# A change to a kernel

A Trainium2 kernel in Tile for eight cores. Each change is traced through the code before it is run; then its result is given, and at the end why.

## The inputs

From the reference program:

~~~python
kernel_name = 'mk_seq_preln_d2_jaxref_r8_7f50ee'
~~~

The reference program's inputs, by name, type and shape, before any split over the cores:

~~~text
L0_attn_x: bfloat16 [2, 512, 256]
L0_attn_Wq: bfloat16 [256, 256]
L0_attn_bq: bfloat16 [256]
L0_attn_Wk: bfloat16 [256, 256]
L0_attn_bk: bfloat16 [256]
L0_attn_Wv: bfloat16 [256, 256]
L0_attn_bv: bfloat16 [256]
L0_attn_Wo: bfloat16 [256, 256]
L0_attn_bo: bfloat16 [256]
L0_ffn_gate_w: bfloat16 [8, 256]
L0_ffn_w_gate: bfloat16 [8, 256, 176]
L0_ffn_w_up: bfloat16 [8, 256, 176]
L0_ffn_w_down: bfloat16 [8, 176, 256]
L0_ffn_sw_gate: bfloat16 [256, 704]
L0_ffn_sw_up: bfloat16 [256, 704]
L0_ffn_sw_down: bfloat16 [704, 256]
L0_ffn_shared_gate_w: bfloat16 [256, 1]
L1_attn_Wqkv: bfloat16 [256, 768]
L1_attn_bqkv: bfloat16 [768]
L1_attn_Wout: bfloat16 [256, 256]
L1_attn_bout: bfloat16 [256]
L1_attn_slopes: bfloat16 [16]
L1_ffn_router_w: bfloat16 [256, 8]
L1_ffn_gate_w: bfloat16 [8, 256, 512]
L1_ffn_up_w: bfloat16 [8, 256, 512]
L1_ffn_down_w: bfloat16 [8, 512, 256]
~~~

## The kernel

This version passes the check below. Parts that the changes do not touch are left out, as marked.

~~~python
import concourse.bass as bass
import concourse.tile as tile
from concourse import mybir
F32 = mybir.dt.float32
F16 = mybir.dt.float16
BF = mybir.dt.bfloat16
I32 = mybir.dt.int32
U32 = mybir.dt.uint32
ACT = mybir.ActivationFunctionType
OP = mybir.AluOpType
X = mybir.AxisListType.X
GROUPS = [list(range(8))]
EPS = 1e-5
LO, HI = 1e-26, 1e37
CAP = 48
def input_shard_spec():
    return {"L0_attn_x": ("core_a", None, None)}
def kernel(tc, ins, outs):
    nc = tc.nc
    with (
        tc.sbuf_pool(name="sb", bufs=1) as sb,
        tc.sbuf_pool(name="wk", bufs=3) as wk,
        tc.psum_pool(name="ps", bufs=2) as ps,
        nc.allow_low_precision("fp16 activations"),
        nc.allow_non_contiguous_dma("small strided loads"),
    ):
        body = Body(tc, nc, sb, wk, ps, ins, outs)
        with tc.manual_schedule():
            body.run()
class Body:
    def __init__(self, tc, nc, sb, wk, ps, ins, outs):
        self.tc, self.nc, self.sb, self.wk, self.ps, self.ins, self.outs = tc, nc, sb, wk, ps, ins, outs
        self.n = 0
        self.tiles = {}
    def t(self, shape, dt, name):
        if name not in self.tiles:
            self.tiles[name] = self.sb.tile(shape, dt, name=name, tag=name)
        return self.tiles[name]
    def w(self, shape, dt, tag, bufs=None):
        self.n += 1
        return self.wk.tile(shape, dt, name=f"{tag}_{self.n}", tag=tag, bufs=bufs)
    def bank(self, shape=(128, 4, 128), dt=F32):
        self.n += 1
        return self.ps.tile(list(shape), dt, name=f"bk_{self.n}", tag="bk", bufs=4)
    def one(self, shape=(128, 512), dt=F32):
        self.n += 1
        return self.ps.tile(list(shape), dt, name=f"one_{self.n}", tag="one", bufs=2)
    def misc(self, shape=(128, 512), dt=F32):
        self.n += 1
        return self.ps.tile(list(shape), dt, name=f"misc_{self.n}", tag="misc", bufs=2)
    def memz(self, eng, t, shape_f32):
        eng.memset(t, 0.0)
    def warm(self, n, cols=512, pool=None):
        if not n:
            return
        p = (pool or self.misc)([128, 512])
        for _ in range(n):
            self.nc.tensor.matmul(p[:, 0:cols], lhsT=self.junk[:, 0:128], rhs=self.junk[:, 0:cols], start=True, stop=True)
    def ln_stat(self, px, act=False, first=False):
        nc = self.nc
        st = self.w([128, 6], F32, "bnst", 2)
        if first:
            nc.scalar.activation(out=self.acc[:], in_=px[:], func=ACT.Copy)
        nc.vector.bn_stats(out=st[:], in_=px[:])
        if not (first or act):
            nc.scalar.activation(out=self.acc[:], in_=px[:], func=ACT.Copy)
        mv = self.w([128, 2], F32, "bnmv", 2)
        nc.vector.bn_aggr(out=mv[:], in_=st[:])
        ve = self.ve = self.w([128, 1], F32, "bnve", 2)
        rs = self.w([128, 1], F32, "bnrs", 2)
        if act:
            lv = self.w([128, 1], F32, "bnlv", 2)
            nc.scalar.activation(out=lv[:], in_=mv[:, 1:2], func=ACT.Ln, bias=self.eps[:])
            nc.scalar.activation(out=rs[:], in_=lv[:], func=ACT.Exp, scale=-0.5)
            nc.scalar.activation(out=self.acc[:], in_=px[:], func=ACT.Copy)
        else:
            nc.vector.tensor_scalar_add(ve[:], mv[:, 1:2], EPS)
            nc.gpsimd.tensor_tensor(out=rs[:], in0=ve[:], in1=self.mhalf[:, 1:2], op=OP.pow)
        return mv, rs
    def ln_stat2(self, pxs, sd=None):
        nc = self.nc
        for b, p in enumerate(pxs):
            dst = self.acc[:, 128 * b:128 * b + 128]
            if b == 0:
                nc.scalar.activation(out=dst, in_=p, func=ACT.Copy)
            else:
                nc.vector.tensor_copy(out=dst, in_=p)
        st = self.w([128, 2, 6], F32, "bnst2", 2)
# ... lines 89 to 94 left out
        rs = self.w([128, 1], F32, "bnrs", 2)
        if sd is not None:
            nc.gpsimd.tensor_tensor(out=sd, in0=ve[:], in1=self.mhalf[:, 0:1], op=OP.pow)
        nc.gpsimd.tensor_tensor(out=rs[:], in0=ve[:], in1=self.mhalf[:, 1:2], op=OP.pow)
        return mv, rs
    def ln_T(self, name, mv, rs, dve=False):
# ... lines 101 to 110 left out
        for k in range(2):
            if dve:
                nc.vector.tensor_copy(out=hT[k][:], in_=pt[k][:])
            else:
                nc.scalar.activation(out=hT[k][:], in_=pt[k][:], func=ACT.Copy)
        for k in range(2):
            lT.append(self.t([128, 128], F16, f"lT{name}{k}"))
            nc.vector.tensor_tensor(out=lT[k][:], in0=pt[k][:], in1=hT[k][:], op=OP.subtract)
        return hT, lT, xn
    def router(self, n, hT, lT, wr):
        pr = self.misc([128, n])
        for i, x in enumerate((hT, lT)):
            for k in range(2):
                self.nc.tensor.matmul(pr[:], lhsT=x[k][:], rhs=wr[:, k, :], start=(i + k == 0), stop=(i + k == 2))
        return pr
    def run(self):
# ... lines 127 to 134 left out
        def load_nat(eng, k):
            wnat[k] = t([128, 2, 256], BF, "nat" + k)
            eng.dma_start(out=wnat[k][:], in_=ins["L0_attn_" + k].rearrange("(o p) c -> p o c", p=128))
# ... lines 138 to 179 left out
        nc.gpsimd.tensor_tensor(out=mask4[:], in0=mask[:, 0:4], in1=mask[:, 4:8], op=OP.add)
        mask2 = t([128, 2], F32, "mask2")
        nc.gpsimd.tensor_tensor(out=mask2[:], in0=mask4[:, 0:2], in1=mask4[:, 2:4], op=OP.add)
        nid = t([128, 128], F32, "nid")
        nc.gpsimd.tensor_scalar_mul(nid[:], id32[:], -1.0)
# ... lines 185 to 195 left out
        def stat(i):
            nc.vector.bn_stats(out=bst[:, i, :], in_=xt[:, i, :])
        def aggr(i):
            nc.vector.bn_aggr(out=bmv[:, i, :], in_=bst[:, i, :])
        def rstd(a):
            nc.vector.tensor_scalar_add(bve[:, a:a + 2], bmv[:, a:a + 2, 1], EPS)
            nc.scalar.activation(out=bve[:, a:a + 2], in_=bve[:, a:a + 2], func=ACT.Ln)
            nc.scalar.activation(out=brs[:, a:a + 2], in_=bve[:, a:a + 2], func=ACT.Exp, scale=-0.5)
        def norm(i):
            nc.vector.tensor_scalar(
                out=xh[:, i, :], in0=xt[:, i, :], scalar1=bmv[:, i, 0:1], scalar2=brs[:, i:i + 1], op0=OP.subtract, op1=OP.mult
            )
# ... lines 208 to 215 left out
        darg = t([128, 16, 64], F32, "darg")
        dmat = t([128, 16, 64], F16, "dmat")
        def dargs(q):
            nc.gpsimd.tensor_tensor(
                out=darg[:, 8 * q:8 * q + 8], in0=dif[:].unsqueeze(1).to_broadcast([128, 8, 64]),
                in1=slf[:, 8 * q:8 * q + 8].unsqueeze(2).to_broadcast([128, 8, 64]), op=OP.mult,
            )
        def dexp(q):
            nc.scalar.activation(out=dmat[:, 8 * q:8 * q + 8], in_=darg[:, 8 * q:8 * q + 8], func=ACT.Exp)
        dargs(0)
        self.warm(91, 45)
        own_pe = nc.tensor.partition_id() & 3
        def wtrans(k, pt):
            for o in range(2):
                for c in range(2):
                    nc.tensor.transpose(pt[:, c, o, :], wnat[k][:, o, c * 128:(c + 1) * 128], idb[:])
            return pt
# ... lines 233 to 235 left out
        wT["Wk"] = t([128, 2, 256], BF, "TWk")
        nc.scalar.activation(out=wT["Wk"][:], in_=ptk[:].rearrange("p c o q -> p c (o q)"), func=ACT.Copy)
        ptq = wtrans("Wq", self.one([128, 2, 2, 128], BF))
        norm(0), norm(1), norm(2), norm(3)
# ... lines 240 to 242 left out
        def xtr(i):
            for k in range(2):
                nc.tensor.transpose(pxt[i // 2][:, k, i % 2 * 128:i % 2 * 128 + 128], xh[:, i, k * 128:(k + 1) * 128], idh[:])
        xtr(0), xtr(1)
        nc.scalar.activation(out=xT[:, :, 0:256], in_=pxt[0][:], func=ACT.Copy)
        xtr(2), xtr(3)
        nc.vector.tensor_copy(out=xT[:, :, 256:512], in_=pxt[1][:])
# ... lines 250 to 263 left out
        def row(nm, off, n):
            r = t([128, n], BF, "row" + nm + str(off))
            nc.sync.dma_start(out=r[:], in_=ins[nm][off:off + n].partition_broadcast(128))
            return r
# ... lines 268 to 278 left out
        nc.gpsimd.memset(bor[:].bitcast(F32), 0.0)
        nc.sync.dma_start(out=bor[0:1, :], in_=ins["L0_attn_bo"][0:256].unsqueeze(0))
        nc.sync.dma_start(out=grow[0:8, :], in_=ins["L0_ffn_gate_w"][:, :])
        nc.sync.dma_start(out=grow[8:9, :], in_=ins["L0_ffn_shared_gate_w"].rearrange("c o -> o c"))
        nc.sync.dma_start(out=grow[9:10, :], in_=ins["L0_attn_bv"][0:256].unsqueeze(0))
        bqkv = t([128, 768], BF, "bqkv")
        nc.gpsimd.memset(bqkv[:].bitcast(F32), 0.0)
        nc.sync.dma_start(out=bqkv[3:4, :], in_=ins["L1_attn_bqkv"][0:768].unsqueeze(0))
        wqkv = t([128, 2, 768], BF, "wqkv")
        nc.sync.dma_start(out=wqkv[:], in_=ins["L1_attn_Wqkv"].rearrange("(k p) i -> p k i", p=128))
# ... lines 289 to 310 left out
        def load1(e):
            nc.sync.dma_start(out=wg1[e][:], in_=ins["L1_ffn_gate_w"][e].rearrange("(k p) i -> p k i", p=128))
            nc.sync.dma_start(out=wu1[e][:], in_=ins["L1_ffn_up_w"][e].rearrange("(k p) i -> p k i", p=128))
            nc.sync.dma_start(out=wd1[e][:], in_=ins["L1_ffn_down_w"][e].rearrange("(c p) h -> p c h", p=128))
        EARLY = 5
        for e in range(EARLY):
            load1(e)
        KT = [t([128, 2, 256], F16, f"KT{i}") for i in range(2)]
        qz = t([128, 2, 8, 128], F16, "qz")
        pqs = {}
        def kproj(g, i):
            pk = (self.one if g else self.bank)([128, 256])
            for c in range(2):
                nc.tensor.matmul(
                    pk[:], lhsT=wT["Wk"][:, c, g * 128:(g + 1) * 128], rhs=xT[:, c, i * 256:i * 256 + 256], start=(c == 0), stop=(c == 1)
                )
            return pk
        def qproj(g):
            pqs[g] = self.misc([128, 1, 128])
            for c in range(2):
                nc.tensor.matmul(
                    pqs[g][:, 0, :], lhsT=wT["Wq"][:, c, g * 128:(g + 1) * 128], rhs=xT[:, c, bass.ds(own_pe * 128, 128)],
                    start=(c == 0), stop=(c == 1),
                )
        def zq(u, a=0, b=4):
            g, o = u // 2, u % 2 * 4
            nc.vector.scalar_tensor_tensor(
                out=qz[:, g, o + a:o + b, :], in0=pqs[g][:].to_broadcast([128, b - a, 128]), scalar=bqc[:, g:g + 1],
                in1=mask[:, o + a:o + b].unsqueeze(2).to_broadcast([128, b - a, 128]), op0=OP.add, op1=OP.mult,
            )
        def vproj(a):
            pv = self.one([128, 2, 256])
            for i in (a, a + 1):
                for c in range(2):
                    nc.tensor.matmul(pv[:, i - a, :], lhsT=xT[:, c, i * 128:(i + 1) * 128], rhs=WvT[:, c, :], start=(c == 0), stop=(c == 1))
            nc.vector.tensor_copy(out=vaug[:, a:a + 2, :, 0:16], in_=pv[:].rearrange("p t (h d) -> p t h d", h=16))
        pTs = {}
        def ST(u, kc):
            st = self.bank()
            g, o = u // 2, u % 2 * 4
            nc.tensor.matmul(
                st[:].rearrange("p j i -> p (j i)"), lhsT=KT[kc // 2][:, g, kc % 2 * 128:kc % 2 * 128 + 128],
                rhs=qz[:, g, o:o + 4, :].rearrange("p j i -> p (j i)"), start=True, stop=True,
            )
            pTs[u, kc] = self.w([128, 4, 128], BF, "pT", 8)
            nc.scalar.activation(out=pTs[u, kc][:], in_=st[:], func=ACT.Exp)
        def PV(u, kc):
            for j in range(4):
                h = 4 * u + j
                nc.tensor.matmul(
                    po[:, h, :], lhsT=pTs[u, kc][:, j, :], rhs=vaug[:, kc, h, :],
                    start=(u == 0 and kc == 0 and j == 0), stop=(kc == 3), skip_group_check=True,
                )
# ... lines 364 to 367 left out
        def ctx(a, b):
            nc.vector.reciprocal(out=rec[:, a:b], in_=po[:, a:b, 16])
            nc.vector.tensor_tensor(
                out=ctxh[:, a:b, :], in0=po[:, a:b, 0:16], in1=rec[:, a:b].unsqueeze(2).to_broadcast([128, b - a, 16]), op=OP.mult
            )
        def rng(a, b, i):
            nc.vector.tensor_reduce(out=am[:, i:i + 1], in_=po[:, a:b, :], axis=mybir.AxisListType.XY, op=OP.max, apply_absolute_value=True)
            nc.vector.tensor_reduce(out=mn[:, i:i + 1], in_=po[:, a:b, 16], axis=X, op=OP.min)
# ... lines 376 to 397 left out
        kdec = t([128, 16], F32, "kdec")
        nc.gpsimd.tensor_tensor(out=kdec[:], in0=slf[:], in1=pos[:, 0:1].to_broadcast([128, 16]), op=OP.mult)
        kdecA = t([64, 16], F32, "kdecA")
        nc.gpsimd.tensor_scalar(out=pos[:, 1:2], in0=pos[:, 0:1], scalar1=64.0, scalar2=None, op0=OP.add)
        nc.gpsimd.tensor_tensor(out=kdecA[:], in0=slf[0:64], in1=pos[0:64, 1:2].to_broadcast([64, 16]), op=OP.mult)
        age = t([128, 4, 3], F32, "age")
        nc.gpsimd.iota(age[:], pattern=[[128, 4], [-128, 3]], base=-128, channel_multiplier=0, allow_small_or_imprecise_dtypes=True)
# ... lines 405 to 407 left out
        slm = t([128, 2, 8], F32, "slm")
        nc.gpsimd.tensor_tensor(out=slm[:], in0=slf[:].rearrange("p (g j) -> p g j", g=2), in1=mask[:].unsqueeze(1).to_broadcast([128, 2, 8]), op=OP.mult)
        sl4 = t([128, 2, 4], F32, "sl4")
        nc.gpsimd.tensor_tensor(out=sl4[:], in0=slm[:, :, 0:4], in1=slm[:, :, 4:8], op=OP.add)
# ... lines 412 to 416 left out
        nc.gpsimd.tensor_tensor(
            out=coef[:], in0=age[:].rearrange("p a b -> p (a b)").unsqueeze(2).to_broadcast([128, 12, 2]),
            in1=slp[:].unsqueeze(1).to_broadcast([128, 12, 2]), op=OP.mult,
        )
        bd = t([128, 2, 16], F32, "bd")
        nc.gpsimd.tensor_copy(out=bd[:], in_=mask2[:].unsqueeze(2).to_broadcast([128, 2, 16]))
        dqa = t([128, 2, 128], F32, "dqa")
        nc.gpsimd.tensor_tensor(
            out=dqa[:], in0=ineg[:].unsqueeze(1).to_broadcast([128, 2, 128]),
            in1=slp[:].unsqueeze(2).to_broadcast([128, 2, 128]), op=OP.mult,
        )
        dq = dqa
# ... lines 429 to 444 left out
        nc.gpsimd.memset(R4[:], 0.0)
        v2 = t([128, 8, 4, 16], F16, "v2")
        nc.gpsimd.memset(v2[:].rearrange("p a q d -> p (a q d)").bitcast(F32), 0.0)
        selc = t([128, 8], F16, "selc")
        nc.gpsimd.tensor_tensor(out=selc[:], in0=idh[:, 0:8], in1=idh[:, 32:40], op=OP.add)
        selm = t([128, 8, 64], F16, "selm")
        nc.gpsimd.tensor_copy(out=selm[:], in_=selc[:].unsqueeze(2).to_broadcast([128, 8, 64]))
        cat = t([128, 128], F16, "cat")
        nc.gpsimd.memset(cat[:].bitcast(F32), 0.0)
# ... lines 454 to 476 left out
        def octxT(k):
            pc = self.misc([128, 128], F16)
            nc.tensor.transpose(pc[:], cf[:, k * 128:(k + 1) * 128], idh[:])
            nc.vector.tensor_scalar_add(cT[:, k, :], pc[:], bvT[:, k:k + 1])
        def oproj(k):
            nc.tensor.matmul(px[:], lhsT=cT[:, k, :], rhs=WoT[:, k, :], start=False, stop=(k == 1))
        pxT = []
        def pxT_first():
            for c in range(2):
                cs = slice(128 * c, 128 * c + 128)
                pxT.append(self.bank([128, 128]))
                nc.tensor.matmul(pxT[c][:], lhsT=xo[:, cs], rhs=idb[:], start=True, stop=False)
                nc.tensor.matmul(pxT[c][:], lhsT=bor[:, cs], rhs=onesq[:], start=False, stop=False)
        def pxT_oproj(k):
            for c in range(2):
                nc.tensor.matmul(pxT[c][:], lhsT=WoT[:, k, 128 * c:128 * c + 128], rhs=cT[:, k, :], start=False, stop=False)
        def obias():
            nc.tensor.matmul(px[:], lhsT=idb[:], rhs=xo[:], start=True, stop=False)
            nc.tensor.matmul(px[:], lhsT=onesq[:], rhs=bor[:], start=False, stop=False)
# ... lines 496 to 507 left out
        def colsum(i, pool):
            cs = slice(256 * i, 256 * i + 256)
            pc = pool([128, 256])
            for k in range(2):
                nc.tensor.matmul(pc[:], lhsT=selw[:], rhs=wqkv[:, k, cs], start=(k == 0), stop=False)
            nc.tensor.matmul(pc[:], lhsT=idh[:], rhs=bqkv[:, cs], start=False, stop=True)
            return cs, pc
# ... lines 515 to 526 left out
        def wm_copy(i, k):
            nc.gpsimd.tensor_copy(out=wm[i][:, k, :, 0:48], in_=(wg0, wu0)[i][:, k, :, 128:176])
# ... lines 529 to 538 left out
        nc.scalar.activation(out=dq[:], in_=dqa[:], func=ACT.Exp)
        nc.scalar.activation(out=c32[:, cs0], in_=pc0[:], func=ACT.Copy)
        nc.scalar.activation(out=c32[:, cs1], in_=pc1[:], func=ACT.Copy)
        mv, rs = self.ln_stat(px, act=True)
        pf = self.misc([1, 1])
# ... lines 544 to 548 left out
        for c in range(2):
            nc.tensor.matmul(pxT[c][:], lhsT=mv[:, 0:1].to_broadcast([128, 128]), rhs=nid[:], start=False, stop=True)
            cen.append(t([128, 128], F32, f"cen{c}"))
            nc.vector.tensor_copy(out=cen[c][:], in_=pxT[c][:])
            hT.append(t([128, 128], F16, f"hT0{c}"))
        pR = self.misc([128, 128])
        nc.tensor.matmul(pR[:], lhsT=rs[:].to_broadcast([128, 128]), rhs=id32[:], start=True, stop=True)
        for c in range(2):
            nc.vector.tensor_tensor(out=hT[c][:], in0=pR[:], in1=cen[c][:], op=OP.mult)
# ... lines 558 to 562 left out
        def attention_max():
# ... lines 564 to 566 left out
            for h in range(16):
# ... lines 568 to 572 left out
                P = self.w([128, 4, 128], BF, "pT", 8)
# ... lines 574 to 577 left out
                PT = self.w([128, 4, 128], BF, "pT", 8)
# ... lines 579 to 585 left out
        with tc.If(nc.values_load(flag[:], min_val=0, max_val=1) != 0):
# ... lines 587 to 590 left out
            for c in range(2):
                xn = self.w([128, 2, 128], F32, "xnm")
                sl = acc[:, 128 * c:128 * c + 128]
                nc.vector.tensor_scalar(out=xn[:, 0], in0=sl, scalar1=mv[:, 0:1], scalar2=None, op0=OP.subtract)
                nc.vector.tensor_scalar(out=xn[:, 1], in0=sl, scalar1=mv[:, 0:1], scalar2=rs[:], op0=OP.subtract, op1=OP.mult)
                for i, dst in enumerate((rH[c], hT[c])):
                    pt = self.misc([128, 128])
# ... lines 598 to 614 left out
        for b in range(2):
            hb = dmat[64 * b:64 * b + 64]
            nc.gpsimd.affine_select(out=hb, in_=hb, pattern=[[0, 16], [1, 64]], compare_op=OP.is_ge, fill=0.0, base=0, channel_multiplier=-1)
        def gu(u, mid=None):
            pu = []
            sl = None
            for q in range(2):
                pu.append(self.bank([128, 3, 128]))
                for c in range(3):
                    for k in range(2):
                        if u < 4:
                            w = (wg0, wu0)[q][:, k, 2 * u + c, 0:128] if c < 2 else wm[q][:, k, 2 * u:2 * u + 2, :].rearrange("p o m -> p (o m)")
                        else:
                            o = (u - 4) * 384 + c * 128
                            w = (sg0, su0)[q][:, k, o:o + 128]
                        nc.tensor.matmul(pu[q][:, c, :], lhsT=w, rhs=hT[k][:], start=(k == 0), stop=(k == 1))
                if q == 0:
                    sl = self.w([128, 3, 128], F32, "sl0")
                    nc.scalar.activation(out=sl[:], in_=pu[0][:], func=ACT.Silu)
                    if mid:
                        mid()
            return pu[1], sl
        def hid(pu, sl, cw=None):
            if cw is not None:
                sc = self.w([128, 3, 128], F32, "sc0")
                nc.vector.tensor_tensor(out=sc[:], in0=cw[:], in1=sl[:], op=OP.mult)
                sl = sc
            h = self.w([128, 3, 128], F16, "h0")
            nc.vector.tensor_tensor(out=h[:], in0=pu[:], in1=sl[:], op=OP.mult)
            return h
        def cweights(u):
            pc = self.misc([128, 3, 128])
            for c in range(3):
                nc.tensor.matmul(pc[:, c, :], lhsT=selc[:, 2 * u + c:2 * u + c + 1].to_broadcast([128, 128]) if c < 2 else selm[:, 2 * u:2 * u + 2, :].rearrange("p o m -> p (o m)"), rhs=catT[:], start=True, stop=True)
            return pc
        pd0 = self.one([128, 384])
        pd = [pd0[:, 0:128], self.one([128, 128])[:]]
        psd = pd0[:, 128:384]
        def down(u, h):
            if u < 4:
                for b, c in [(b, c) for b in range(2) for c in range(3)]:
                    w = wdm[:, 2 * u + c, 128 * b:128 * b + 128] if c < 2 else wdr[:, u, 128 * b:128 * b + 128]
                    nc.tensor.matmul(pd[b], lhsT=h[:, c, :], rhs=w, start=(u + c == 0), stop=(u == 3 and c == 2))
                return
            for c in range(3):
                    nc.tensor.matmul(psd, lhsT=h[:, c, :], rhs=sd0[:, 3 * (u - 4) + c, :], start=(u == 4 and c == 0), stop=(u == 5 and c == 2))
        prs = []
        g4 = gu(4, lambda: prs.append(self.router(16, rH, rL, wr0)))
        lg = prs[0]
        top = t([128, 8], F32, "top0")
        nc.vector.max(out=top[:], in_=lg[:, 0:8])
        tix = t([128, 8], U32, "tix0")
        nc.vector.max_index(tix[:], top[:], lg[:, 0:8])
        dsg = t([128, 2], F32, "dsg")
        nc.vector.tensor_scalar_mul(dsg[:, 1:2], lg[:, 8:9], rs[:])
        nc.vector.tensor_scalar(out=dsg[:, 0:1], in0=top[:, 0:1], scalar1=top[:, 1:2], scalar2=rs[:], op0=OP.subtract, op1=OP.mult)
        sgt = t([128, 2], F32, "sgt")
        nc.scalar.activation(out=sgt[:], in_=dsg[:], func=ACT.Tanh, scale=0.5)
        g5 = gu(5)
        h4 = hid(*g4)
        tif = t([128, 8], F32, "tif0")
        nc.vector.tensor_copy(out=tif[:], in_=tix[:])
        sg = t([128, 2], F32, "sg")
        nc.vector.tensor_scalar(out=sg[:], in0=sgt[:], scalar1=0.5, scalar2=0.5, op0=OP.mult, op1=OP.add)
        w2 = t([128, 1], F32, "w2")
        nc.vector.tensor_scalar(out=w2[:], in0=sgt[:, 0:1], scalar1=-0.5, scalar2=0.5, op0=OP.mult, op1=OP.add)
        nc.vector.tensor_scalar(out=cat[:, 0:8], in0=iot[:], scalar1=tif[:, 0:1], scalar2=sg[:, 0:1], op0=OP.is_equal, op1=OP.mult)
        nc.vector.tensor_scalar(out=cat[:, 32:40], in0=iot[:], scalar1=tif[:, 1:2], scalar2=w2[:], op0=OP.is_equal, op1=OP.mult)
        g0 = gu(0)
        pct = self.misc([128, 128], F16)
        nc.tensor.transpose(pct[:], cat[:], idh[:])
        down(4, h4)
        h5 = hid(*g5)
        catT = t([128, 128], F16, "catT")
        nc.vector.tensor_copy(out=catT[:], in_=pct[:])
        cws = []
        g1 = gu(1, lambda: cws.append(cweights(0)))
        cw0 = cws[0]
        cw1 = cweights(1)
        down(5, h5)
        h0 = hid(*g0, cw0)
        shd = t([128, 256], F32, "shd")
        nc.scalar.activation(out=shd[:], in_=psd, func=ACT.Copy, scale=sg[:, 1:2])
        g2 = gu(2)
        cw2 = cweights(2)
        down(0, h0)
        h1 = hid(*g1, cw1)
        nc.gpsimd.tensor_tensor(out=acc[:], in0=shd[:], in1=acc[:], op=OP.add)
        g3 = gu(3, lambda: cws.append(cweights(3)))
        cw3 = cws[1]
        down(1, h1)
        h2 = hid(*g2, cw2)
        down(2, h2)
        for b in range(2):
            nc.tensor.matmul(pd[b], lhsT=self.id32[:], rhs=acc[:, 128 * b:128 * b + 128], start=False, stop=False)
        h3 = hid(*g3, cw3)
        down(3, h3)
        wr1 = t([128, 2, 8], F32, "wr1")
        nc.gpsimd.tensor_copy(out=wr1[:], in_=r1b[:])
        pid = nc.gpsimd.partition_id()
        own_pl = pid & 3
        grp = (pid & 4) * 64
        Ua = t([128, 8, 64], F32, "Ua")
        with tc.collective(replica_groups=GROUPS, shared_outs=[Ua[:]], sems=1) as cc:
            (recv,) = cc.sems
            nc.gpsimd.tensor_tensor(
                out=coef[:], in0=coef[:], in1=val[:].rearrange("p a b -> p (a b)").unsqueeze(2).to_broadcast([128, 12, 2]), op=OP.mult,
            )
            cfm = t([128, 6, 32], F32, "cfm")
            nc.gpsimd.tensor_tensor(
                out=cfm[:], in0=coef[:, bass.ds(own_pl * 3, 3), :].rearrange("p r g -> p (r g)").unsqueeze(2).to_broadcast([128, 6, 32]),
                in1=bd[:].rearrange("p r e -> p (r e)").unsqueeze(1).to_broadcast([128, 6, 32]), op=OP.mult,
            )
            mv, rs = self.ln_stat2(pd, R4[:, 3:4])
            self.warm(1, 512, self.bank)
            mh = t([128, 1], F16, "mh")
            nc.vector.tensor_copy(out=mh[:], in_=mv[:, 0:1])
            hT, lT, pt = [], [], []
            for k in range(2):
                pt.append(self.misc([128, 128]))
                nc.tensor.transpose(pt[k][:], acc[:, k * 128:(k + 1) * 128], self.id32[:])
            for k in range(2):
                hT.append(t([128, 128], F16, f"rh{k}"))
                nc.scalar.activation(out=hT[k][:], in_=pt[k][:], func=ACT.Copy)
            for k in range(2):
                lT.append(t([128, 128], F16, f"rl{k}"))
                nc.vector.tensor_tensor(out=lT[k][:], in0=pt[k][:], in1=hT[k][:], op=OP.subtract)
                if k == 0:
                    nc.vector.tensor_copy(out=R4[:, 0:2], in_=mh[:].to_broadcast([128, 2]))
                    nc.vector.tensor_tensor(out=R4[:, 2:3], in0=mv[:, 0:1], in1=mh[:], op=OP.subtract)
            kdr = t([128, 16], F32, "kdr")
            rs2 = t([128, 1], F32, "rs2")
            nc.vector.reciprocal(out=rs2[:], in_=self.ve[:])
            nc.vector.tensor_scalar_mul(kdr[:], kdec[:], rs2[:])
            kdAr = t([64, 16], F32, "kdAr")
            nc.vector.tensor_scalar_mul(kdAr[:], kdecA[:], rs2[0:64])
            accb = t([128, 256], F32, "accb")
            nc.gpsimd.tensor_tensor(out=accb[:], in0=acc[:], in1=boutr[:], op=OP.add)
            pk = self.bank([128, 256])
            pv = self.bank([128, 256])
            pqk = [self.bank([128, 2, 128]) for _ in range(2)]
            def kv(r, k):
                for i, p in enumerate((pk, pv)):
                    nc.tensor.matmul(p[:], lhsT=r[k][:], rhs=wqkv[:, k, 256 + 256 * i:512 + 256 * i], start=(r is hT and k == 0), stop=False)
            kv(hT, 0), kv(hT, 1), kv(lT, 0)
            p4 = self.misc([128, 128])
            nc.tensor.transpose(p4[:], R4[:], self.id32[:])
            R4T = t([128, 128], F16, "R4T")
            nc.scalar.activation(out=R4T[:], in_=p4[:], func=ACT.Copy)
            kv(lT, 1)
            def qkT(i, g):
                for r in (hT, lT):
                    for k in range(2):
                        o = 256 * i + 128 * g
                        nc.tensor.matmul(
                            pqk[i][:, g, :], lhsT=wqkv[:, k, o:o + 128], rhs=r[k][:], start=(r is hT and k == 0), stop=False,
                        )
            def qk4(i, g):
                o = 256 * i + 128 * g
                nc.tensor.matmul(pqk[i][:, g, :], lhsT=W4[:, o:o + 128], rhs=R4T[:], start=False, stop=True)
            qkT(0, 0)
            for i, p in enumerate((pk, pv)):
                nc.tensor.matmul(p[:], lhsT=R4T[:], rhs=W4[:, 256 + 256 * i:512 + 256 * i], start=False, stop=True)
            pR = self.misc([128, 128])
            nc.tensor.matmul(pR[:], lhsT=rs[:].to_broadcast([128, 128]), rhs=self.id32[:], start=True, stop=True)
            Rs = t([128, 128], F32, "Rs")
            kd = t([128, 256], F16, "kd")
            hd = "p (h d) -> p h d"
            nc.vector.tensor_tensor(
                out=kd[:].rearrange(hd, h=16), in0=pk[:].rearrange(hd, h=16), in1=kdr[:].unsqueeze(2).to_broadcast([128, 16, 16]), op=OP.mult,
            )
            for dst, sc in ((v1, 1.0), (v2, rs2[:])):
                if dst is v2:
                    nc.scalar.activation(out=Rs[:], in_=pR[:], func=ACT.Copy)
                nc.scalar.activation(out=dst[:, :, 0:4:3, :], in_=pv[:].rearrange("p (a r d) -> p a r d", a=8, r=2), func=ACT.Copy, scale=sc)
            qk4(0, 0), qkT(0, 1), qk4(0, 1)
            qn = t([128, 2, 128], F16, "qn")
            nc.vector.tensor_tensor(out=qn[:], in0=pqk[0][:], in1=Rs[:].unsqueeze(1).to_broadcast([128, 2, 128]), op=OP.mult)
            q1 = t([128, 2, 2, 128], F16, "q1")
            k1 = t([128, 2, 128], F16, "k1")
            for r in range(2):
                nc.vector.tensor_scalar_mul(q1[:, :, r, :], qn[:], mask2[:, r:r + 1])
            def states(p, k, n):
                for g in range(2):
                    for j in range(4):
                        a = 4 * g + j
                        nc.tensor.matmul(p[32 * j:32 * j + 32, g, :], lhsT=k[0:n, 32 * a:32 * a + 32], rhs=v1[0:n, a, 0:4:3, :], start=True, stop=True)
            pU = self.misc([128, 2, 32])
            states(pU, kd, 128)
            U = t([128, 64], F32, "U")
            nc.scalar.activation(out=U[:], in_=pU[:].rearrange("p g e -> p (g e)"), func=ACT.Copy)
            inc = cc.remote_dma_broadcast_einops(Ua[:], U[:], remote_sem=recv, repeat="R p f -> S p R f")
            qkT(1, 0), qk4(1, 0)
            qkT(1, 1), qk4(1, 1)
            for g in range(2):
                nc.scalar.activation(out=k1[:, g], in_=pqk[1][:, g], func=ACT.Copy)
            kdA = t([64, 256], F16, "kdA")
            nc.vector.tensor_tensor(
                out=kdA[:].rearrange(hd, h=16), in0=pk[0:64].rearrange(hd, h=16), in1=kdAr[:].unsqueeze(2).to_broadcast([64, 16, 16]), op=OP.mult,
            )
            qd = t([128, 2, 128], F16, "qd")
            nc.gpsimd.tensor_tensor(out=qd[:], in0=qn[:], in1=dq[:], op=OP.mult)
            qB = t([128, 2, 64], F16, "qB")
            nc.gpsimd.tensor_tensor(out=qB[:], in0=qn[:, :, 64:128], in1=dq[:, :, 0:64], op=OP.mult)
            pw = self.one([128, 8])
            for k in range(2):
                nc.tensor.matmul(pw[:], lhsT=col1[:].to_broadcast([128, 128]), rhs=r1b[:, k, :], start=(k == 0), stop=(k == 1))
            nws = t([128, 8], F32, "nws")
            nc.vector.tensor_scalar_mul(nws[:], pw[:], -1.0)
            sd = [t([128, 2, 2, 64], F16, f"sc{j}") for j in range(4)]
            dv = dmat[:].rearrange("p (g j r) i -> p j g r i", g=2, j=4)
            pss = [self.bank([128, 2, 2, 64]) for _ in range(4)]
            for g in range(2):
                for b in range(2):
                    bs = slice(64 * b, 64 * b + 64)
                    for j in range(4):
                        sl = slice(32 * j, 32 * j + 32)
                        nc.tensor.matmul(pss[j][bs, g], lhsT=k1[sl, g, bs], rhs=q1[sl, g, :, bs], start=True, stop=True)
            pA = self.misc([128, 2, 32])
            states(pA, kdA, 64)
            po1 = [self.one([128, 2, 64]), self.misc([128, 2, 64])]
            for p in po1:
                nc.tensor.matmul(p[:].rearrange("p g i -> p (g i)"), lhsT=self.junk[:, 0:128], rhs=self.junk[:, 0:128], start=True, stop=False, skip_group_check=True)
            raw = [self.w([128, 2, 2, 64], F16, "raw", 2) for _ in range(2)]
            for j in range(2, 4):
                nc.scalar.activation(out=raw[j - 2][:], in_=pss[j][:], func=ACT.Copy)
            for j in range(4):
                if j == 2:
                    SA = t([128, 2, 32], F16, "SA")
                    nc.vector.tensor_tensor(
                        out=SA[:], in0=pA[:], in1=bd[:].rearrange("p r e -> p (r e)").unsqueeze(1).to_broadcast([128, 2, 32]), op=OP.mult
                    )
                nc.vector.tensor_tensor(out=sd[j][:], in0=(pss[j] if j < 2 else raw[j - 2])[:], in1=dv[:, j], op=OP.mult)
            def intra(j):
                for g in range(2):
                    for r in range(2):
                        for b in range(2):
                            bs = slice(64 * b, 64 * b + 64)
                            nc.tensor.matmul(
                                po1[b][32 * j:32 * j + 32, g, :], lhsT=v2[bs, 4 * g + j, 2 * r:2 * r + 2, :], rhs=sd[j][bs, g, r, :],
                                start=False, stop=False, skip_group_check=True,
                            )
            def inter(b, S, q):
                for g in range(2):
                    for j in range(4):
                        sl = slice(32 * j, 32 * j + 32)
                        nc.tensor.matmul(po1[b][sl, g, :], lhsT=S[sl, g, :], rhs=q[sl, g, :], start=False, stop=(S is not SA), skip_group_check=True)
            px2 = [self.one([128, 128])[:], self.bank([128, 128])[:]]
            for b in range(2):
                nc.tensor.matmul(px2[b], lhsT=self.id32[:], rhs=accb[:, 128 * b:128 * b + 128], start=True, stop=False)
            inter(1, SA, qB)
            for j in range(4):
                intra(j)
            cc.wait_inc(recv, inc, acquire=[Ua[:]])
        Sb = t([128, 3, 2, 32], F16, "Sb")
        nc.gpsimd.tensor_tensor(
            out=Sb[:].rearrange("p r g e -> p (r g e)"), in0=Ua[:].rearrange("p r f -> p (r f)")[:, bass.ds(grp, 192)],
            in1=cfm[:].rearrange("p r e -> p (r e)"), op=OP.mult,
        )
        for e in range(EARLY, 8):
            for wt in (wg1, wu1, wd1):
                nc.gpsimd.memset(wt[e][0:1, 0, 0:2], 0.0)
        for e in range(EARLY, 8):
            load1(e)
        for r in range(3):
            for b in range(2):
                inter(b, Sb[:, r], qd[:, :, 64 * b:64 * b + 64])
        oT = t([128, 2, 128], F16, "oT")
        nc.scalar.activation(out=oT[:, :, 0:64], in_=po1[0][:], func=ACT.Copy)
        nc.vector.tensor_copy(out=oT[:, :, 64:128], in_=po1[1][:])
        for b in range(2):
            for g in range(2):
                nc.tensor.matmul(px2[b], lhsT=oT[:, g, :], rhs=wout[:, g, 128 * b:128 * b + 128], start=False, stop=(g == 1))
        mv, rs = self.ln_stat2(px2)
        self.warm(1)
        xr = []
        for k in range(2):
            pt = self.misc([128, 128])
            nc.tensor.transpose(pt[:], acc[:, k * 128:(k + 1) * 128], self.id32[:])
            xr.append(t([128, 128], F32, f"xr{k}"))
            nc.scalar.activation(out=xr[k][:], in_=pt[:], func=ACT.Copy)
        pr = self.bank([128, 8])
        for k in range(2):
            nc.tensor.matmul(pr[:], lhsT=xr[k][:], rhs=wr1[:, k, :], start=(k == 0), stop=(k == 1))
        def gu1(e, halves=1):
            n = 4 // halves
            h = self.w([128, 4, 128], BF, "h1")
            for a in range(halves):
                pu = []
                for q, wt in enumerate((wg1, wu1)):
                    pu.append(self.bank())
                    for c in range(n):
                        o = (a * n + c) * 128
                        for k in range(2):
                            nc.tensor.matmul(pu[q][:, c, :], lhsT=wt[e][:, k, o:o + 128], rhs=hT1[k][:], start=(k == 0), stop=(k == 1))
                    if q == 0:
                        sl = self.w([128, 4, 128], F32, "sl1", 3)
                        nc.scalar.activation(out=sl[:, 0:n], in_=pu[0][:, 0:n], func=ACT.Silu)
                nc.vector.tensor_tensor(out=h[:, a * n:a * n + n], in0=pu[1][:, 0:n], in1=sl[:, 0:n], op=OP.mult)
            return h
        yb = t([128, 256], BF, "yb")
        self.warm(3)
        lgr = t([128, 8], F32, "lgr")
        nc.vector.scalar_tensor_tensor(out=lgr[:], in0=nws[:], scalar=mv[:, 0:1], in1=pr[:], op0=OP.mult, op1=OP.add)
        top = t([128, 8], F32, "top1")
        nc.vector.max(out=top[:], in_=lgr[:])
        oh = t([128, 9], F16, "oh")
        nc.vector.tensor_scalar(out=oh[:, 0:8], in0=lgr[:], scalar1=top[:, 0:1], scalar2=None, op0=OP.is_equal)
        nc.vector.tensor_scalar(out=oh[:, 8:9], in0=top[:, 0:1], scalar1=rs[:], scalar2=17.5, op0=OP.mult, op1=OP.is_gt)
        xh1 = t([128, 2, 128], F16, "xh1")
        nc.vector.tensor_scalar(
            out=xh1[:], in0=acc[:].rearrange("p (k c) -> p k c", k=2), scalar1=mv[:, 0:1], scalar2=rs[:], op0=OP.subtract, op1=OP.mult
        )
        pp = self.misc([128, 8])
        nc.tensor.matmul(pp[:], lhsT=ones, rhs=base8[:], start=True, stop=False)
        nc.tensor.matmul(pp[:], lhsT=lt[:], rhs=oh[:, 0:8], start=False, stop=True)
        pn = self.one([1, 9])
        nc.tensor.matmul(pn[:], lhsT=col1[:], rhs=oh[:], start=True, stop=True)
        self.warm(2)
        slot = t([128, 8], F32, "slot")
        slt = t([128, 1], F32, "slt")
        nc.vector.scalar_tensor_tensor(out=slot[:], in0=pp[:], scalar=1.0, in1=oh[:, 0:8], op0=OP.mult, op1=OP.mult, accum_out=slt[:])
        G = t([128, 8, 64], F16, "G")
        for a in range(2):
            nc.vector.tensor_scalar(out=G[:, 4 * a:4 * a + 4], in0=ig[:, 4 * a:4 * a + 4], scalar1=slt[:], scalar2=None, op0=OP.is_equal)
        tg = t([128, 1], F32, "tg")
        nc.vector.tensor_scalar(out=tg[:], in0=top[:, 0:1], scalar1=rs[:], scalar2=17.5, op0=OP.mult, op1=OP.min)
        mp = t([128, 1], F32, "mp")
        nc.scalar.activation(out=mp[:], in_=tg[:], func=ACT.Tanh, scale=0.5)
        hP = {}
        for a in range(2):
            for k in (1, 0):
                px = self.bank([128, 4, CAP])
                nc.tensor.matmul(px[:], lhsT=xh1[:, k, :], rhs=G[:, 4 * a:4 * a + 4, 0:CAP], start=True, stop=True)
                hP[a, k] = t([128, 4, CAP], F16, f"hP{a}{k}")
                for m in (slice(0, 2), slice(2, 4)) if a == 0 else (slice(0, 4),):
                    if k == 0:
                        nc.scalar.activation(out=hP[a, k][:, m], in_=px[:, m], func=ACT.Copy)
                    else:
                        nc.vector.tensor_copy(out=hP[a, k][:, m], in_=px[:, m])
        nc.vector.tensor_scalar(out=mp[:], in0=mp[:], scalar1=0.5, scalar2=0.5, op0=OP.mult, op1=OP.add)
        nmax = t([1, 2], F32, "nmax")
        nc.vector.tensor_reduce(out=nmax[:, 0:1], in_=pn[:, 0:8], axis=X, op=OP.max)
        nc.vector.tensor_reduce(out=nmax[:, 1:2], in_=pn[:], axis=X, op=OP.add)
        nmx = t([1, 1], F32, "nmx")
        nc.vector.tensor_scalar(out=nmx[:], in0=nmax[:, 1:2], scalar1=-128.0, scalar2=float(CAP), op0=OP.add, op1=OP.mult)
        flag1 = t([1, 1], I32, "flag1")
        nc.vector.tensor_scalar(out=flag1[:], in0=nmax[:, 0:1], scalar1=nmx[:], scalar2=CAP + 0.5, op0=OP.add, op1=OP.is_gt)
        GT = t([128, 4, 128], F16, "GT")
        pu2 = {}
        sl2s = {}
        def proj2(g, q):
            pu2[g, q] = self.bank([128, 2, 4, CAP])
            for j in range(2):
                e = 2 * g + j
                for c in range(4):
                    for k in range(2):
                        nc.tensor.matmul(
                            pu2[g, q][:, j, c, :], lhsT=(wg1, wu1)[q][e][:, k, c * 128:c * 128 + 128], rhs=hP[e // 4, k][:, e % 4, :],
                            start=(k == 0), stop=(k == 1),
                        )
        def gate2(g):
            proj2(g, 0)
            sl = self.w([128, 4, 128], F32, "sl1", 3)
            sl2s[g] = sl[:].rearrange("p c i -> p (c i)")[:, 0:8 * CAP].rearrange("p (j c i) -> p j c i", j=2, c=4)
            nc.scalar.activation(out=sl2s[g], in_=pu2[g, 0][:], func=ACT.Silu)
        def up2(g):
            proj2(g, 1)
            nc.vector.tensor_tensor(out=hS[g][:, :, :, 0:CAP], in0=pu2[g, 1][:], in1=sl2s[g], op=OP.mult)
        Y = [t([128, 256], BF, f"Y{g}") for g in range(4)]
        def down2(g):
            py = self.one([128, 256])
            for c in range(4):
                for j in range(2):
                    nc.tensor.matmul(
                        py[64 * j:64 * j + 64, :], lhsT=hS[g][:, j, c, :], rhs=wd1[2 * g + j][:, c, :], start=(c == 0), stop=(c == 3)
                    )
            nc.scalar.activation(out=Y[g][:], in_=py[:], func=ACT.Copy)
        def down2h(g):
            for b in range(2):
                cs = slice(128 * b, 128 * b + 128)
                py = self.bank([128, 128])
                for c in range(4):
                    for j in range(2):
                        nc.tensor.matmul(
                            py[64 * j:64 * j + 64, :], lhsT=hS[g][:, j, c, :], rhs=wd1[2 * g + j][:, c, cs], start=(c == 0), stop=(c == 3)
                        )
                if b == 0:
                    nc.vector.tensor_copy(out=Y[g][:, cs], in_=py[:])
                else:
                    nc.scalar.activation(out=Y[g][:, cs], in_=py[:], func=ACT.Copy)
        gate2(0)
        pg = self.misc([128, 4, 128], F16)
        for g in range(4):
            nc.tensor.transpose(pg[:, g, :], G[:, 2 * g:2 * g + 2, :].rearrange("p e m -> p (e m)"), idh[:])
        up2(0)
        nc.scalar.activation(out=GT[:], in_=pg[:], func=ACT.Copy)
        gate2(1), up2(1), gate2(2), gate2(3), up2(2), up2(3)
        for g in range(3):
            down2(g)
        down2h(3)
        pb = self.misc([128, 256])
        for g in range(4):
            nc.tensor.matmul(pb[:], lhsT=GT[:, g, :], rhs=Y[g][:], start=(g == 0), stop=(g == 3))
        nc.vector.scalar_tensor_tensor(out=yb[:], in0=pb[:], scalar=mp[:], in1=acc[:], op0=OP.mult, op1=OP.add)
        def down1(e, h):
            pd = self.one([128, 256])
            for c in range(4):
                nc.tensor.matmul(pd[:], lhsT=h[:, c, :], rhs=wd1[e][:, c, :], start=(c == 0), stop=(c == 3))
            nc.vector.scalar_tensor_tensor(
                out=(yb if e == 7 else acc)[:], in0=pd[:], scalar=cm[:, e:e + 1], in1=acc[:], op0=OP.mult, op1=OP.add,
            )
        with tc.If(nc.values_load(flag1[:], min_val=0, max_val=1) != 0):
            hT1, _, _ = self.ln_T("2", mv, rs)
            lg = t([128, 8], F32, "lg1")
            nc.vector.tensor_scalar(out=lg[:], in0=lgr[:], scalar1=rs[:], scalar2=17.5, op0=OP.mult, op1=OP.min)
            top2 = t([128, 8], F32, "top2")
            nc.vector.max(out=top2[:], in_=lg[:])
            tix = t([128, 8], U32, "tix1")
            nc.vector.max_index(tix[:], top2[:], lg[:])
            tif = t([128, 1], F32, "tif1")
            nc.vector.tensor_copy(out=tif[:], in_=tix[:, 0:1])
            cm = t([128, 8], F32, "cm")
            nc.vector.tensor_scalar(out=cm[:], in0=iot[:], scalar1=tif[:], scalar2=mp[:], op0=OP.is_equal, op1=OP.mult)
            for e in range(8):
                down1(e, gu1(e))
        ya = t([128, 8, 256], BF, "ya")
        with tc.collective(replica_groups=GROUPS, shared_outs=[ya[:]], sems=3) as cc:
            part = [slice(0, 43), slice(43, 86), slice(86, 128)]
            inc = [
                cc.remote_dma_broadcast_einops(ya[p], yb[p], remote_sem=cc.sems[i], repeat="R p f -> S p R f")
                for i, p in enumerate(part)
            ]
            for i, p in enumerate(part):
                cc.wait_inc(cc.sems[i], inc[i], acquire=[ya[p]])
                nc.sync.dma_start(out=self.outs[0][:, :, :].rearrange("b (c p) f -> p (b c) f", p=128)[p], in_=ya[p])
~~~

## The check

Each version is built for the chip and then run in the instruction-level simulator with its race detector on. The run must end, and the outputs must be finite and agree with the reference within bounds. A version can fail by a data race, a semaphore race, a deadlock, NaN or inf, wrong values, a read of memory that it has not written, or a refusal by the build. The simulator fills memory that was never written with NaN and refuses most reads of bytes that still belong to an earlier tile. Tile gives a tile its slot at its first write; tiles of one tag take their slots in the order in which the code first writes them, while other ready work may be reordered; a deadlock over slots is found when the kernel is built. The race detector takes semaphore waits and drains, with what follows from them, as order. Queue order serves between TensorE's matmuls and transposes, except in the row-tile case below; on another engine it does not order a compute instruction's write after an earlier compute instruction's read, whatever the distance. It also counts as data races, when nothing orders them, two engines on one PSUM bank and 32-partition quadrant, reads included; two matmuls from different row tiles of one tiling mode into one bank and quadrant; and two Pool instructions in which different Q7 cores both read or both write the same 16 partitions, the cores being counted from each operand's start partition. A wait on an engine's compute instruction covers its earlier compute instructions. Most reads of SBUF or PSUM bytes last written under another tensor's name are refused, padding included.

## Change 1, to the kernel above

~~~diff
--- before.py
+++ after.py
@@ -821,37 +821,38 @@
                 nc.tensor.matmul(pw[:], lhsT=col1[:].to_broadcast([128, 128]), rhs=r1b[:, k, :], start=(k == 0), stop=(k == 1))
             nws = t([128, 8], F32, "nws")
             nc.vector.tensor_scalar_mul(nws[:], pw[:], -1.0)
-            sd = [t([128, 2, 2, 64], F16, f"sc{j}") for j in range(4)]
-            dv = dmat[:].rearrange("p (g j r) i -> p j g r i", g=2, j=4)
+            sd = [t([128, 2, 2, 64], F16, f"sc{i}") for i in range(4)]
+            dv = dmat[:].rearrange("p (i j r) t -> p i j r t", i=4, j=2)
             pss = [self.bank([128, 2, 2, 64]) for _ in range(4)]
             for g in range(2):
                 for b in range(2):
                     bs = slice(64 * b, 64 * b + 64)
                     for j in range(4):
                         sl = slice(32 * j, 32 * j + 32)
-                        nc.tensor.matmul(pss[j][bs, g], lhsT=k1[sl, g, bs], rhs=q1[sl, g, :, bs], start=True, stop=True)
+                        nc.tensor.matmul(pss[2 * g + j // 2][bs, j % 2], lhsT=k1[sl, g, bs], rhs=q1[sl, g, :, bs], start=True, stop=True)
             pA = self.misc([128, 2, 32])
             states(pA, kdA, 64)
             po1 = [self.one([128, 2, 64]), self.misc([128, 2, 64])]
             for p in po1:
                 nc.tensor.matmul(p[:].rearrange("p g i -> p (g i)"), lhsT=self.junk[:, 0:128], rhs=self.junk[:, 0:128], start=True, stop=False, skip_group_check=True)
             raw = [self.w([128, 2, 2, 64], F16, "raw", 2) for _ in range(2)]
-            for j in range(2, 4):
-                nc.scalar.activation(out=raw[j - 2][:], in_=pss[j][:], func=ACT.Copy)
-            for j in range(4):
-                if j == 2:
+            for i in (1, 3):
+                nc.scalar.activation(out=raw[i // 2][:], in_=pss[i][:], func=ACT.Copy)
+            for i in (0, 2, 1, 3):
+                if i == 1:
                     SA = t([128, 2, 32], F16, "SA")
                     nc.vector.tensor_tensor(
                         out=SA[:], in0=pA[:], in1=bd[:].rearrange("p r e -> p (r e)").unsqueeze(1).to_broadcast([128, 2, 32]), op=OP.mult
                     )
-                nc.vector.tensor_tensor(out=sd[j][:], in0=(pss[j] if j < 2 else raw[j - 2])[:], in1=dv[:, j], op=OP.mult)
-            def intra(j):
-                for g in range(2):
+                nc.vector.tensor_tensor(out=sd[i][:], in0=(raw[i // 2] if i % 2 else pss[i])[:], in1=dv[:, i], op=OP.mult)
+            def intra(i):
+                g = i // 2
+                for j in (2 * (i % 2), 2 * (i % 2) + 1):
                     for r in range(2):
                         for b in range(2):
                             bs = slice(64 * b, 64 * b + 64)
                             nc.tensor.matmul(
-                                po1[b][32 * j:32 * j + 32, g, :], lhsT=v2[bs, 4 * g + j, 2 * r:2 * r + 2, :], rhs=sd[j][bs, g, r, :],
+                                po1[b][32 * j:32 * j + 32, g, :], lhsT=v2[bs, 4 * g + j, 2 * r:2 * r + 2, :], rhs=sd[i][bs, j % 2, r, :],
                                 start=False, stop=False, skip_group_check=True,
                             )
             def inter(b, S, q):
@@ -863,8 +864,8 @@
             for b in range(2):
                 nc.tensor.matmul(px2[b], lhsT=self.id32[:], rhs=accb[:, 128 * b:128 * b + 128], start=True, stop=False)
             inter(1, SA, qB)
-            for j in range(4):
-                intra(j)
+            for i in (0, 2, 1, 3):
+                intra(i)
             cc.wait_inc(recv, inc, acquire=[Ua[:]])
         Sb = t([128, 3, 2, 32], F16, "Sb")
         nc.gpsimd.tensor_tensor(
~~~

### Trace

1. The diff, hunk by hunk.
 - `sd` and `dv`: the tags `sc0`..`sc3` and the shape [128,2,2,64] F16 stay. The index becomes `i`, and `dmat` is viewed as `(i j r)` with i=4, j=2, where it was `(g j r)`.
 - The score matmul's output moves from `pss[j][bs, g]` to `pss[2 * g + j // 2][bs, j % 2]`: four PSUM tiles of pool tag `bk`, bufs=4.
 - `raw` copies: ScalarE now reads `pss[1]` and `pss[3]` instead of 2 and 3; tag `raw`, bufs=2.
 - The multiply loop runs in the order 0, 2, 1, 3, with `SA` made before i=1.
 - `intra(i)` takes g from i and loops over two values of j; it reads `sd[i][bs, j % 2, r, :]`.
 - The calls of `intra` run in the order 0, 2, 1, 3.
 - No semaphore is touched.

2. Head indexing through `dv`. The old view gives head 8g+2j+r. The new one gives head 4i+2j'+r, with i = 2g + j//2 and j' = j%2.
 - First: g=0, j=0 gives i=0, j'=0, head r in both.
 - Middle: g=0, j=3 gives i=1, j'=1, head 4+2+r = 6+r; the old form gives 6+r.
 - Last: g=1, j=3 gives i=3, j'=1, head 12+2+r = 14+r; the old form gives 8+6+r.
 The decay matrix is paired with the same heads. `dv[:, i]` has shape [128,2,2,64], which matches `sd[i]`.

3. Extents of the score outputs. `bank([128, 2, 2, 64])` in F32 is 2·2·64·4 = 1024 bytes per partition, so one tile lies in one 2 KiB bank. `pss[..][bs, j % 2]` is [64, 2, 64], and the moving operand `q1[sl, g, :, bs]` is [32, 2, 64]. All 16 matmuls cover every tile: `pss[0]` gets g=0, j=0,1; `pss[1]` gets g=0, j=2,3; `pss[2]` gets g=1, j=0,1; `pss[3]` gets g=1, j=2,3; each for both b. No byte is left unwritten before the reads.

4. Row tiles of the score matmuls. The operands are `lhsT=k1[sl, g, bs]` with `sl = slice(32 * j, 32 * j + 32)`. K is 32, so the row tile starts at partition 32j, and M is 64, so the output lies at partitions 64b to 64b+63. The mode is the same for all 16 instructions.
 Question: which row tiles write into one bank and quadrant?
 - Before: `pss[j]` is reached only from row tile 32j. Each bank has one row tile, whatever g and b.
 - After, g=0, b=0: j=0 writes `pss[0][0:64, 0]` from rows 0-31. j=1 writes `pss[0][0:64, 1]` from rows 32-63. j=2 writes `pss[1][0:64, 0]` from rows 64-95. j=3 writes `pss[1][0:64, 1]` from rows 96-127.
 - Middle, g=0, b=1: j=0 and j=1 both write `pss[0]`, partitions 64-127.
 - Last, g=1, b=1: j=2 and j=3 both write `pss[3]`, partitions 64-127, from rows 64-95 and 96-127.
 So j=0 and j=1 reach the same bank and the same quadrants 0 and 1 from two different row tiles, one instruction after the other. The columns are disjoint, but that does not separate them: the Trainium skill's PSUM page says that different row tiles may not access one bank at the same time, and that software must synchronise them. It reports an error for two row tiles of one mode in one bank and quadrant.

5. Does anything order the pair? Between the j=0 and j=1 matmuls the inner loop body is a single `nc.tensor.matmul`, with no other engine's instruction and no explicit wait. Both read `k1` and `q1`, written earlier by ScalarE and VectorE, so a wait of the second on those producers cannot stand for completion of the first matmul. The `bk` slot of `pss[0]` is taken at the j=0 write; the j=1 write goes into a tile already held and needs no release.
 Queue order is what remains. The check counts queue order between TensorE instructions except across row tiles, which is exactly this pair. Matmuls on different row groups run concurrently by the Trainium skill's TensorE page, with starts about 4 ns apart; completion in order does not keep their writes apart. The suspicion stands: an unordered pair on one bank and quadrant, occurring in each of the four tiles and both halves, eight pairs in all.

6. Accumulation bits. Each score matmul has `start=True, stop=True` and is never added to. The j=1 start clears bits over bank 0 in quadrants 0 and 1, but j=0's data stay, as only bits are cleared. No value is lost by that route.

7. Slots of tag `bk`. First writes come as `pss[0]`, `pss[1]` in g=0 and `pss[2]`, `pss[3]` in g=1, which is the order of the list. The previous holders are `pk`, `pv` and the two `pqk` tiles. Their last reads (`kdA`, the `v1`/`v2` copies, `qn`, `k1`) are all issued earlier in the code and none needs `pss`. No cycle forms.

8. The copies and multiplies. `raw[0]` comes from `pss[1]` and `raw[1]` from `pss[3]`: i=1 uses `raw[0]` and i=3 uses `raw[1]`, by `i // 2`. For i=0 and i=2, `pss[i]` is read by VectorE directly, so each bank has one reader engine. Each VectorE multiply has at most one PSUM tensor. `SA` is written at the third trip and used first in `inter(1, SA, qB)`, later in the code.

9. `intra`. For i=0: g=0, j=0,1. For i=2: g=1, j=0,1. For i=1: g=0, j=2,3. For i=3: g=1, j=2,3. All eight (g, j) pairs appear once, with `v2[bs, 4 * g + j, ...]` and `sd[i][bs, j % 2, r, :]` naming the same head as step 2. Output `po1[b]` takes row tile 64b only among these matmuls, so b=0 and b=1 stay in different banks. In `inter`, row tile 32j writes quadrant j, which keeps those apart too. The hazard of step 4 does not recur here.

10. Weighing. Index algebra, coverage, slots and PSUM readers all close. The fault is in the score loop: `pss[2 * g + j // 2][bs, j % 2]` puts two row tiles of one mode into one bank and the same two quadrants with nothing between them. It rests on adjacent instructions of one queue, so it does not depend on the schedule. It is met at the first two score matmuls. The values would otherwise be right, so the forecast is a data race by PSUM bank conflict.

Verdict before the run: it fails with a data race (chance of passing: 3 in 100).

### Result

The version failed with a data race.

~~~text
concourse.bass_interp.WorkerRaceCondition: Worker process crashed during simulation: 1 (exit code 1), 2 (exit code 1), 3 (exit code 1), 4 (exit code 1), 5 (exit code 1), 6 (exit code 1), 7 (exit code 1), 8 (exit code 1)
Worker 1 raised bass_rust.PsumBankConflict: PSUM bank conflict (core 0): PE WRITE(bk_194_1441) and the earlier PE WRITE(bk_194_1441) both use PSUM bank 5, partitions 0-31, and nothing orders them: the earlier instruction is PE instruction #816 and engine PE is only synchronized with PE instructions through #810. PSUM collision: two Tensor Engine matmuls from different row tiles (stationary operands at SBUF partitions 0 and 32, tiling mode 32x64) write the same PSUM bank quadrant (partitions 0-63 and 0-63) without ordering. The PE array runs different row tiles of one tiling mode concurrently;  [cut]
Prior Instruction I-1445 :  PE Matmult wait:S[DVE_88]>=157 out=[dt.float32@bk_194_1441_set:[[256, 64], [1, 128]]] in=[dt.float16@q1_1398_set:[[512, 32], [128, 2], [1, 64]], dt.float16@k1_1399_set:[[256, 32], [1, 64]]] start_tensor_calc=True stop_tensor_calc=True tile_size=(32, 64) tile_position=(0, 0) ldweights=False  layer=timed_kernel
Current Instruction I-1446 :  PE Matmult out=[dt.float32@bk_194_1441_set+128:[[256, 64], [1, 128]]] in=[dt.float16@q1_1398_set+16384:[[512, 32], [128, 2], [1, 64]], dt.float16@k1_1399_set+8192:[[256, 32], [1, 64]]] start_tensor_calc=True stop_tensor_calc=True tile_size=(32, 64) tile_position=(32, 0) ldweights=False  layer=timed_kernel
Prior Instruction Traceback:
File "kernel.py", line 29, in kernel
body.run()
File "kernel.py", line 832, in run
nc.tensor.matmul(pss[2 * g + j // 2][bs, j % 2], lhsT=k1[sl, g, bs], rhs=q1[sl, g, :, bs], start=True, stop=True)
~~~

## Trying a fix

Steps 4 and 5 found this. I-1445 and I-1446 are j=0 and j=1, stationary partitions 0 and 32, both writing `bk_194_1441` (`pss[0]`); #816 lies past #810. A repair needs one bank per row tile, so `pss[j]` returns and regrouping moves to its readers.

~~~diff
--- before.py
+++ after.py
@@ -830,5 +830,5 @@
                     for j in range(4):
                         sl = slice(32 * j, 32 * j + 32)
-                        nc.tensor.matmul(pss[2 * g + j // 2][bs, j % 2], lhsT=k1[sl, g, bs], rhs=q1[sl, g, :, bs], start=True, stop=True)
+                        nc.tensor.matmul(pss[j][bs, g], lhsT=k1[sl, g, bs], rhs=q1[sl, g, :, bs], start=True, stop=True)
             pA = self.misc([128, 2, 32])
             states(pA, kdA, 64)
@@ -838,5 +838,6 @@
             raw = [self.w([128, 2, 2, 64], F16, "raw", 2) for _ in range(2)]
             for i in (1, 3):
-                nc.scalar.activation(out=raw[i // 2][:], in_=pss[i][:], func=ACT.Copy)
+                for c in range(2):
+                    nc.scalar.activation(out=raw[i // 2][:, c], in_=pss[2 + c][:, i // 2], func=ACT.Copy)
             for i in (0, 2, 1, 3):
                 if i == 1:
@@ -845,5 +846,9 @@
                         out=SA[:], in0=pA[:], in1=bd[:].rearrange("p r e -> p (r e)").unsqueeze(1).to_broadcast([128, 2, 32]), op=OP.mult
                     )
-                nc.vector.tensor_tensor(out=sd[i][:], in0=(raw[i // 2] if i % 2 else pss[i])[:], in1=dv[:, i], op=OP.mult)
+                if i % 2:
+                    nc.vector.tensor_tensor(out=sd[i][:], in0=raw[i // 2][:], in1=dv[:, i], op=OP.mult)
+                else:
+                    for c in range(2):
+                        nc.vector.tensor_tensor(out=sd[i][:, c], in0=pss[c][:, i // 2], in1=dv[:, i, c], op=OP.mult)
             def intra(i):
                 g = i // 2
~~~

Each `pss[j]` again receives only row tile 32j. Even i gathers from banks 0 and 1 on VectorE, odd i from banks 2 and 3 on ScalarE, so no bank gains a second reader engine. Slots and space stay the same; two ScalarE and two VectorE instructions are added. `dv[:, i, c]` and both operands are [128, 2, 64]. The remaining risk is a fault in the regrouped `intra` that the first one hid, which its unchanged row tiles make unlikely. Chance of passing: 93 in 100.

The patched version passed the check.

The pass confirms that `pss[j][bs, g]`, with the regrouped readers, satisfies the detector and the bounds; the patched version was not run on a chip. It cures the fault, keeping the grouping of `sd`, `dv` and `intra`. It gives up the grouping of `pss` by g: each bank again holds both values of g. "A repair needs one bank per row tile" is too strong: ordering the two writes would serve too.

## Why change 1 failed

The Trainium skill's PSUM page decides the case: different row tiles of one tiling mode may not write one bank and quadrant unordered. Disjoint columns do not help, and queue order does not serve across row tiles.

Before the change `pss[j][bs, g]` tied each bank to the single row tile at 32j, whatever g and b, so no ordering was needed.

A chip would be harmed: the page reports a collision error from four fp32 columns per matmul, and these write 128.

The trace in hindsight. Step 4 decided it, and step 5 closed off any ordering; its eight pairs recount correctly, as four tiles times two halves.

Step 6 says "clears bits over bank 0 in quadrants 0 and 1". This holds only if "bank 0" is read as the bank of `pss[0]`, which the message places in PSUM bank 5. Its conclusion about the bits does not depend on that number.

Steps 2, 3, 8 and 9 recount correctly: heads, 1024 bytes, `raw` indices and the (g, j) cover. The patched version keeps the head pairing of step 2 and the `intra` of step 9, and its pass bears both out. On step 7, the failing version was built and reached the simulator, so no deadlock over slots was found in it. No run showed a second fault.

To carry over. When a change regroups the PSUM outputs of matmuls with K of 64 or less, so that they run as row tiles, list for each bank and quadrant the start partitions of the stationary operands that write it; two different ones of one tiling mode with nothing but queue order between them collide, even at disjoint columns.
